# A change to a kernel

A Trainium2 kernel in raw Bass. Each change is traced through the code before it is run; then its result is given, and at the end why.

## The inputs

From the reference program:

~~~python
kernel_name = 'mk_metaformer_d1_conv_nhwc768_r4_6bacf0'
_drawn_inputs = setup_inputs
def setup_inputs(seed: int=0):
    np.random.seed(seed)
    _w = jnp.asarray
    def _rec_inputs():
        import jax
        import jax.numpy as jnp
        _gk = jax.random.key(seed)
        x = -0.0005963 + 1.001 * jax.random.normal(jax.random.fold_in(_gk, 1), (4, 32, 32, 192), jnp.float32)
        return x
    x = _rec_inputs()
    def _L0_conv_setup():
        import jax, jax.numpy as jnp
        import numpy as np
        B, H, W, DIM, HEADS = (4, 32, 32, 192, 12)
        HD = DIM // HEADS
        key = jax.random.key(seed)
        ks = jax.random.split(key, 5)
        return {'x': jax.random.normal(ks[0], (B, H, W, DIM), jnp.float32), 'qkv_w': jax.random.normal(ks[1], (3 * DIM, DIM), jnp.float32) * 0.02, 'qkv_b': jnp.zeros((3 * DIM,), jnp.float32), 'proj_w': jax.random.normal(ks[2], (DIM, DIM), jnp.float32) * 0.02, 'proj_b': jnp.zeros((DIM,), jnp.float32), 'rel_pos_h': jax.random.normal(ks[3], (2 * H - 1, HD), jnp.float32) * 0.02, 'rel_pos_w': jax.random.normal(ks[4], (2 * W - 1, HD), jnp.float32) * 0.02}
    _L0_conv_all = _L0_conv_setup()
    _L0_conv_in = {k: v for k, v in _L0_conv_all.items() if k in ('qkv_w', 'qkv_b', 'proj_w', 'proj_b', 'rel_pos_h', 'rel_pos_w')}
    del _L0_conv_all
    def _L0_ffn_setup():
        import jax, jax.numpy as jnp
        import numpy as np
        NUM_EXPERT = 8
        TOP_K = 1
        key = jax.random.key(seed)
        ks = jax.random.split(key, 6)
        B, S, D, E, F = (8, 512, 192, 8, 469)
        scale = 0.02
        return {'x': jax.random.normal(ks[0], (B, S, D), dtype=jnp.float32), 'Wg': jax.random.normal(ks[1], (E, D), dtype=jnp.float32) * scale, 'bg': jnp.zeros((E,), dtype=jnp.float32), 'W1': jax.random.normal(ks[2], (E, F, D), dtype=jnp.float32) * scale, 'W2': jax.random.normal(ks[3], (E, F, D), dtype=jnp.float32) * scale, 'W3': jax.random.normal(ks[4], (E, D, F), dtype=jnp.float32) * scale}
    _L0_ffn_all = _L0_ffn_setup()
    _L0_ffn_in = {k: v for k, v in _L0_ffn_all.items() if k in ('Wg', 'bg', 'W1', 'W2', 'W3')}
    del _L0_ffn_all
    return {'x': x, 'L0_conv_qkv_w': _L0_conv_in['qkv_w'], 'L0_conv_qkv_b': _L0_conv_in['qkv_b'], 'L0_conv_proj_w': _L0_conv_in['proj_w'], 'L0_conv_proj_b': _L0_conv_in['proj_b'], 'L0_conv_rel_pos_h': _L0_conv_in['rel_pos_h'], 'L0_conv_rel_pos_w': _L0_conv_in['rel_pos_w'], 'L0_ffn_Wg': _L0_ffn_in['Wg'], 'L0_ffn_bg': _L0_ffn_in['bg'], 'L0_ffn_W1': _L0_ffn_in['W1'], 'L0_ffn_W2': _L0_ffn_in['W2'], 'L0_ffn_W3': _L0_ffn_in['W3']}
def setup_inputs(seed=0):
    import zlib
    import numpy as np
    out = dict(_drawn_inputs(seed))
    spreads = {'L0_conv_qkv_b': (0.0, 0.326), 'L0_conv_proj_b': (0.0, 0.1), 'L0_ffn_bg': (0.0, 0.79)}
    factors = {'L0_conv_qkv_w': 8.0,
     'L0_conv_rel_pos_h': 8.0,
     'L0_conv_rel_pos_w': 8.0,
     'L0_ffn_Wg': 3.602,
     'L0_ffn_W1': 3.376,
     'L0_ffn_W2': 3.343,
     'L0_ffn_W3': 3.348}
    for name, (base, spread) in spreads.items():
        noise = np.random.default_rng([zlib.crc32(name.encode()), seed]).standard_normal(out[name].shape)
        drawn = base * np.exp(spread * noise) if base else spread * noise
        out[name] = jnp.asarray(drawn.astype(out[name].dtype))
    for name, factor in factors.items():
        out[name] = (out[name] * factor).astype(out[name].dtype)
    return out
~~~

## The kernel

This version passes the check below. Parts that the changes do not touch are left out, as marked.

~~~python
from contextlib import ExitStack
import concourse.bass as bass
from concourse import mybir
F32 = mybir.dt.float32
F16 = mybir.dt.float16
I32 = mybir.dt.int32
U32 = mybir.dt.uint32
ALU = mybir.AluOpType
ACT = mybir.ActivationFunctionType
AX = mybir.AxisListType.X
P = 128
B, H, W, D = 4, 32, 32, 192
HEADS, HD = 12, 16
N = H * W
T = B * N
TT = T // P
C = D // 2
BH = B * HEADS
HALF = 512
STEPS = T // HALF
TPS = HALF // P
HS = H // 2
KT = N // P
VW = HD + 1
SCALE = HD ** -0.5
EPS_ATT, EPS_FFN = 1e-6, 1e-5
class Shared:
    pass
class Step:
    def __init__(self, n, group, slot, total, known):
        self.n, self.group, self.slot, self.total, self.known = n, group, slot, total, known
    def before(self, k):
        return not self.known or self.n >= k
    def after(self, k):
        return not self.known or self.n + k < self.total
def steps(engine, total, unroll, body):
    groups = total // unroll
    for j in range(unroll):
        body(Step(j, 0, j, total, True))
    if groups > 2:
        with engine.Fori(1, groups - 1) as g:
            for j in range(unroll):
                body(Step(unroll * g + j, g, j, total, False))
    for n in range(max(unroll, unroll * (groups - 1)), total):
        body(Step(n, n // unroll, n % unroll, total, True))
RUN = 4
BANDS = HS // RUN
def by_key(half):
    return half.rearrange("p (h i c) -> p i h c", h=BANDS, i=2)
def as_keys(half):
    return half.rearrange("p (i h c) -> p i h c", h=BANDS, i=2)
def project(nc, g):
    R = 2 * H - 1
    GROUPS = 3
    GH = HEADS // GROUPS
    X_CHUNKS = ((0, 4), (4, 8), (8, 16), (16, 32))
    ROOTS = ((0, 4), (4, 16), (16, 32))
    Q_BASE = (0, 64, 0)
    RING, PER = 4, 4
    QS, QN = H // PER, N // PER
    with ExitStack() as ctx:
        sb = lambda name, shape, dt=F32: ctx.enter_context(nc.sbuf_tensor(name, shape, dt))
        sem = lambda name: ctx.enter_context(nc.semaphore(name))
        w = [sb("qkv_w_top", [P, 3 * D]), sb("qkv_w_tail", [P, 3 * D])]
        w_hi = [sb("w_hi_top", [P, 3 * D], F16), sb("w_hi_tail", [P, 3 * D], F16)]
        w_lo = [sb("w_lo_top", [P, 3 * D], F16), sb("w_lo_tail", [P, 3 * D], F16)]
        bias, bias16 = sb("qkv_bias", [1, 3 * D]), sb("qkv_bias_parts", [P, 3 * D], F16)
        ones = sb("ones_rows", [P, HALF], F16)
        stats = sb("stats", [P, TT, 6])
        mean, shift = sb("mean", [P, TT]), sb("shift", [P, TT])
        var, rstd, tmp = sb("var", [P, TT]), sb("rstd", [P, TT]), sb("tmp", [P, TT])
        warm = sb("warm", [P, 1])
        xn = sb("xn", [P, 2, TPS, D])
        xt = [sb("xt_hi_top", [P, 2, HALF], F16), sb("xt_lo_top", [P, 2, HALF], F16), sb("xt_tail", [P, 2, HALF], F16)]
        table, table_hi, table_lo = sb("table", [P, 2 * R]), sb("table_hi", [P, 2 * R], F16), sb("table_lo", [P, 2 * R])
        head_mask = sb("head_mask", [P, GH])
        t_hi, t_lo = sb("table_blocks_hi", [P, 2, R, GH], F16), sb("table_blocks_lo", [P, 2, R, GH], F16)
        rel_tiles = g.weights[:, 0:2 * B * N].bitcast(F16).rearrange("p (t b n) -> p t b n", t=4, b=B)
        k_tiles = g.weights[:, 2 * B * N:2 * B * N + 4 * HALF].bitcast(F16)
        k_hi, k_lo = (k_tiles[:, 4 * HALF * part:4 * HALF * (part + 1)].rearrange("p (s m n) -> p s m n", s=2, m=2) for part in range(2))
        rel = [[rel_tiles[:, 2 * part + j] for j in range(2)] for part in range(2)]
        stack = g.att_sb[:].rearrange("p t d -> p (t d)").bitcast(F16).rearrange("p (g n) -> p g n", g=GROUPS)
        ps = ctx.enter_context(nc.psum_tensor("project_ps", [P, 8, HALF], F32))
        T_PS, QK_PS, V_PS = 0, 2, 5
        x_loaded = [sem(f"x_loaded{c}") for c in range(len(X_CHUNKS))]
        w_loaded, bias_loaded, ident_loaded, table_loaded = sem("w_loaded"), sem("bias_loaded"), sem("ident_loaded"), sem("table_loaded")
# ... lines 87 to 93 stand in the diff
        v_ready, v_copied = sem("v_ready"), sem("v_copied")
        q_stored = sem("q_stored")
        k_stored = [sem(f"k_stored{j}") for j in range(2)]
        rel_ready, rel_hi_done, rel_lo_done = sem("rel_ready"), sem("rel_hi_done"), sem("rel_lo_done")
        rel_stored = g.rel_stored
        def parts(m):
            return ((0, 64, 0), (64, 128, 1)) if m == 0 else ((0, 64, 2), (64, 128, None)) if m == 1 else ((0, 128, None),)
        PARTS = 5
        def qk_hi_tile(m, at, to, group, n):
            tokens = slice(n * HALF, (n + 1) * HALF)
            if group is not None:
                return stack[at:to, group, tokens]
            return k_hi[at:to, n % 2, m - 1, :]
        def qk_lo_tile(m, at, to, group, n):
            tokens = slice(n * HALF, (n + 1) * HALF)
            if group is not None:
                return stack[64 - at:128 - at, group, tokens]
            return k_lo[at:to, n % 2, m - 1, :]
        def in_order(m, at, to, group):
            product = ps[at:to, QK_PS + m, :]
            if group is None:
                return product
            return product.rearrange("p (i h c) -> p i h c", i=2, h=BANDS)
        def rows_of(tile, group):
            return tile if group is None else tile.rearrange("p (h i c) -> p i h c", i=2, h=BANDS)
        def hi_before(n, m):
            return PARTS * n + (0, 2, 4)[m]
        def product(u, axis):
            at = u % RING * 2
            both = ps[:, at:at + 2, :]
            return both.rearrange("p k (l b q) -> p b q (k l)", l=2, b=B) if axis == 0 else both.rearrange("p k (i c l) -> p c (k i) l", i=4, l=RUN)
        def by_query(tile, axis, quarter):
            if axis == 0:
                return tile[:, :, quarter * QN:(quarter + 1) * QN].rearrange("p b (q l) -> p b q l", l=RUN)
            return tile.rearrange("p b (h w l) -> p (b h) w l", w=W, l=RUN)[:, :, quarter * QS:(quarter + 1) * QS, :]
        def rel_out(u, axis, i):
            at, i = u % RING * 2, i % QS
            if axis:
                return ps[:, at + i // 4, i % 4 * P:(i % 4 + 1) * P]
            h, l = i // RUN, i % RUN
            return ps[:, at + l // 2, l % 2 * QN:(l % 2 + 1) * QN].rearrange("p (b h w) -> p h b w", h=2, w=W)[:, h]
        def store_table(queue, n, part):
            group, axis = n // 2, n % 2
            heads = slice(group * GH, (group + 1) * GH)
            queue.dma_start(g.rel_split[axis, part, :, heads].rearrange("r h b n -> r h (b n)"),
                            rel[part][n % 2][:].rearrange("p b n -> p (b n)")).then_inc(rel_stored[part][n % 2], 16)
        block = ctx.enter_context(nc.Block())
        @block.sync
        def _(sp):
            at, to = X_CHUNKS[0]
            sp.dma_start(g.x_sb[:, at:to, :], g.x_tiles[:, at:to, :]).then_inc(x_loaded[0], 16)
            for c in range(1, len(X_CHUNKS)):
                at, to = X_CHUNKS[c]
                sp.dma_start(g.x_sb[:, at:to, :], g.x_tiles[:, at:to, :]).then_inc(x_loaded[c], 16)
            for r in range(8):
                for axis in range(2):
                    sp.dma_start(table[r * HD:(r + 1) * HD, axis * R:(axis + 1) * R], g.rel_tables[axis]).then_inc(table_loaded, 16)
            sp.dma_start(head_mask[:], g.head_mask_dram).then_inc(table_loaded, 16)
            for n in range(STEPS):
                image, j = n // 2, n % 2
                sp.wait_ge(lo_done, PARTS * n + PARTS)
                half = slice(j * HALF, (j + 1) * HALF)
                for part, tile in enumerate((k_hi, k_lo)):
                    sp.dma_start(g.qk_split[1, part, image * D:image * D + 64, half], tile[64:128, j, 0, :]).then_inc(k_stored[j], 16)
                    sp.dma_start(g.qk_split[1, part, image * D + 64:(image + 1) * D, half], tile[:, j, 1, :]).then_inc(k_stored[j], 16)
                if j:
                    tokens = slice(image * N, (image + 1) * N)
                    for group in range(GROUPS):
                        base = Q_BASE[group]
                        rows = slice(image * D + group * 64, image * D + group * 64 + 64)
                        sp.dma_start(g.qk_split[0, 0, rows, :], stack[base:base + 64, group, tokens]).then_inc(q_stored, 16)
                        sp.dma_start(g.qk_split[0, 1, rows, :], stack[64 - base:128 - base, group, tokens]).then_inc(q_stored, 16)
            for n in range(2 * GROUPS):
                sp.wait_ge(rel_lo_done, PER * (n + 1))
                store_table(sp, n, 1)
                if n == 3:
                    sp.wait_ge(q_stored, 16 * 2 * GROUPS * B)
                    for j in range(2):
                        sp.wait_ge(k_stored[j], 64 * (STEPS // 2))
                        for part in range(2):
                            sp.wait_ge(rel_stored[part][j], 16)
                    load_products(sp, g, 0, 0)
                    load_positions(sp, g, 0, 0)
        @block.gpsimd
        def _(pool):
            nc.gpsimd.memset(ones[:], 1.0).then_inc(ones_set, 1)
            nc.gpsimd.memset(bias16[:], 0.0).then_inc(bias_cleared, 1)
            pool.wait_ge(ones_set, 1)
            pool.wait_ge(bias_cleared, 1)
            nc.gpsimd.memset(g.v_sb[:], 1.0).then_inc(v_sb_ones, 1)
            def normalize(n):
                pool.wait_ge(shift_done, 2 if n < 4 else 3)
                if n >= 2:
                    pool.wait_ge(xt_ps_ready, 2 * n - 2)
                for i in range(TPS):
# ... lines 189 to 194 stand in the diff
            nc.gpsimd.tensor_copy(table_hi[:], table[:]).then_inc(table_chain, 1)
            pool.wait_ge(table_chain, 1)
            nc.gpsimd.tensor_tensor(table_lo[:], table[:], table_hi[:], ALU.subtract).then_inc(table_chain, 1)
            pool.wait_ge(table_chain, 2)
            for h in range(GH):
                for dst, of in ((t_hi, table_hi), (t_lo, table_lo)):
                    nc.gpsimd.tensor_scalar(dst[:, :, :, h], of[:].rearrange("p (a s) -> p a s", a=2), head_mask[:, h:h + 1], None,
                                            ALU.mult).then_inc(blocks_ready, 1)
                if 3 + h < STEPS:
                    normalize(3 + h)
            normalize(STEPS - 1)
            for j in range(B):
                pool.dma_start(g.k_side[j][HD:K_LO, :], g.key_rows_dram[0:2 * HS, :]).then_inc(g.att_consts_loaded, 16)
                pool.dma_start(g.k_side[j][LOWER + HD:ROWS, :], g.key_rows_dram[2 * HS:, :]).then_inc(g.att_consts_loaded, 16)
        @block.vector
        def _(dve):
            def statistics(tiles):
                for t in tiles:
                    for c, (at, _) in enumerate(X_CHUNKS):
                        if t == at:
                            dve.wait_ge(x_loaded[c], 16)
                    nc.vector.bn_stats(stats[:, t, :], g.x_sb[:, t, :]).then_inc(stats_done, 1)
            def roots(call):
                at, to = ROOTS[call]
                dve.wait_ge(stats_done, to)
                inverse_root(nc, dve, stats, mean, var, rstd, shift, tmp, EPS_ATT, chain, root, root_done, shift_done, slice(at, to), call)
            nc.vector.memset(warm[:], 1.0).then_inc(warm_set, 1)
            statistics(range(0, 4))
            roots(0)
# ... lines 224 to 239 stand in the diff
                nc.vector.tensor_tensor(as_keys(xt[1][:, j, :]), by_key(ps[:, T_PS, :]), as_keys(xt[0][:, j, :]),
                                        ALU.subtract).then_inc(xt_lo_ready, 1)
                dve.wait_ge(xt_hi_ready, 2 * n + 2)
                nc.vector.tensor_tensor(as_keys(xt[2][64:128, j, :]), by_key(ps[0:64, T_PS + 1, :]), as_keys(xt[2][0:64, j, :]),
                                        ALU.subtract).then_inc(xt_lo_ready, 1)
            def low_products(n, m):
                if m == 1 and n >= 2:
                    dve.wait_ge(k_stored[n % 2], 64 * (n // 2))
                for i, (at, to, group) in enumerate(parts(m)):
                    dve.wait_ge(hi_done, hi_before(n, m) + i + 1)
# ... lines 250 to 270 stand in the diff
                j, axis = n % 2, n % 2
                dve.wait_ge(rel_hi_done, u + 1)
                if n >= 2:
                    dve.wait_ge(rel_stored[1][j], 16 * (n // 2))
                nc.vector.tensor_tensor(by_query(rel[1][j], axis, quarter), product(u, axis), by_query(rel[0][j], axis, quarter),
                                        ALU.subtract).then_inc(rel_lo_done, 1)
        @block.scalar
        def _(act):
            act.dma_start(w[0][:], g.qkv_wt[0:P, :]).then_inc(w_loaded, 16)
            for half in range(2):
                act.dma_start(w[1][half * 64:half * 64 + 64, :], g.qkv_wt[P:D, :]).then_inc(w_loaded, 16)
            act.dma_start(g.ident[:], g.ident_dram).then_inc(ident_loaded, 16)
            act.dma_start(bias[:], g.qkv_b).then_inc(bias_loaded, 16)
            act.wait_ge(warm_set, 1)
            nc.scalar.activation(warm[:], warm[:], ACT.Sqrt).then_inc(warm_set, 1)
            def take_root(call):
                at, to = ROOTS[call]
                act.wait_ge(root, 2 * call + 1)
                nc.scalar.activation(rstd[:, at:to], var[:, at:to], ACT.Sqrt).then_inc(root_done, 1)
            take_root(0)
            act.wait_ge(w_loaded, 48)
            for half in range(2):
                q_and_v = lambda t: t[:].rearrange("p (a d) -> p a d", a=3)[:, 0:3:2, :]
                nc.scalar.activation(q_and_v(w_hi[half]), q_and_v(w[half]), ACT.Copy).then_inc(w_hi_done, 1)
                nc.scalar.activation(w_hi[half][:, D:2 * D], w[half][:, D:2 * D], ACT.Copy, scale=SCALE).then_inc(w_hi_done, 1)
            act.wait_ge(bias_loaded, 16)
            act.wait_ge(bias_cleared, 1)
            q_and_v = lambda t: t[0:1, :].rearrange("p (a d) -> p a d", a=3)[:, 0:3:2, :]
            nc.scalar.activation(q_and_v(bias16), q_and_v(bias), ACT.Copy).then_inc(bias_hi_done, 1)
            nc.scalar.activation(bias16[0:1, D:2 * D], bias[:, D:2 * D], ACT.Copy, scale=SCALE).then_inc(bias_hi_done, 1)
            def high_tokens(n):
                j = n % 2
                if n >= 2:
                    act.wait_ge(v_ready, 2 * n - 2)
                act.wait_ge(xt_ps_ready, 2 * n + 1)
                nc.scalar.activation(as_keys(xt[0][:, j, :]), by_key(ps[:, T_PS, :]), ACT.Copy).then_inc(xt_hi_ready, 1)
                act.wait_ge(xt_ps_ready, 2 * n + 2)
                nc.scalar.activation(as_keys(xt[2][0:64, j, :]), by_key(ps[0:64, T_PS + 1, :]), ACT.Copy).then_inc(xt_hi_ready, 1)
            def high_products(n, m):
                act.wait_ge(qk_ready, 3 * n + m + 1)
                if m == 1 and n >= 2:
                    act.wait_ge(k_stored[n % 2], 64 * (n // 2))
# ... lines 313 to 323 stand in the diff
                if n == 0:
                    high_tokens(1)
                if n == 0:
                    act.wait_ge(v_sb_ones, 1)
                for i in range(2):
                    act.wait_ge(v_ready, 2 * n + i + 1)
                    tiles = g.v_sb[:, n // 2 * HEADS:(n // 2 + 1) * HEADS, n % 2 * 4 + 2 * i:n % 2 * 4 + 2 * i + 2, 0:HD]
# ... lines 331 to 337 stand in the diff
                j, axis = n % 2, n % 2
                act.wait_ge(rel_ready, u + 1)
                if n >= 2:
                    act.wait_ge(rel_stored[0][j], 16 * (n // 2))
                    act.wait_ge(rel_lo_done, PER * (n - 1))
                nc.scalar.activation(by_query(rel[0][j], axis, quarter), product(u, axis), ACT.Copy).then_inc(rel_hi_done, 1)
                if quarter == PER - 1:
                    act.wait_ge(rel_hi_done, u + 1)
                    store_table(act, n, 0)
        @block.tensor
        def _(pe):
            def transposes(n):
                j = n % 2
                if n == 0:
                    pe.wait_ge(xn_first, TPS)
                else:
                    pe.wait_ge(xn_next, TPS * n)
                    pe.wait_ge(xt_lo_ready, 2 * n)
                for i in range(TPS):
                    last = nc.tensor.transpose(ps[:, T_PS, i * P:(i + 1) * P], xn[:, j, i, 0:P], g.ident[:])
                last.then_inc(xt_ps_ready, 1)
                for i in range(TPS):
                    last = nc.tensor.transpose(ps[0:64, T_PS + 1, i * P:(i + 1) * P], xn[:, j, i, P:D], g.ident[:])
                last.then_inc(xt_ps_ready, 1)
            def passes(n):
                j = n % 2
                return ((w_hi[0], xt[0][:, j]), (w_lo[0], xt[0][:, j]), (w_hi[0], xt[1][:, j]), (w_lo[1], xt[2][:, j]), (w_hi[1], xt[2][:, j]))
            def products(n, m):
# ... lines 366 to 374 stand in the diff
                    if n:
                        pe.wait_ge(v_copied, 2 * n + i - 1)
                    for t in range(2):
                        out = ps[:, V_PS + i, t * D:(t + 1) * D]
                        keys = slice((2 * i + t) * P, (2 * i + t + 1) * P)
                        for k, (weights, tokens) in enumerate(passes(n)):
                            nc.tensor.matmul(out, tokens[:, keys], weights[:, 2 * D:3 * D], start=(k == 0), stop=False)
                        last = nc.tensor.matmul(out, ones[:, 0:P], bias16[:, 2 * D:3 * D], start=False, stop=True)
# ... lines 383 to 391 stand in the diff
                if 1 <= n < STEPS - 1:
                    transposes(n + 1)
                products(n, 1)
                products(n, 2)
                if n == 0:
                    transposes(1)
                values(n)
            pe.wait_ge(blocks_ready, 2 * GH)
            pe.wait_ge(lo_done, PARTS * STEPS)
            pe.wait_ge(v_copied, 2 * STEPS)
            for u in range(2 * GROUPS * PER):
                n, quarter = u // PER, u % PER
                group, axis = n // 2, n % 2
                if u >= RING:
                    pe.wait_ge(rel_lo_done, u - RING + 1)
                image = stack[:, group, :].rearrange("p (b h w l) -> p b h w l", b=B, w=W, l=RUN)
                for i in range(quarter * QS, (quarter + 1) * QS):
                    queries = image[:, :, i // RUN, :, i % RUN] if axis == 0 else image[:, :, :, i, :]
                    out = rel_out(u, axis, i)
                    rows = slice(H - 1 - i, 2 * H - 1 - i)
                    high, low = (t[:, axis, rows, :].rearrange("p s h -> p (s h)") for t in (t_hi, t_lo))
                    nc.tensor.matmul(out, high, queries, start=True, stop=False)
                    last = nc.tensor.matmul(out, low, queries, start=False, stop=True)
                last.then_inc(rel_ready, 1)
def load_products(sp, g, head, slot):
    q, k, inc = g.q_side[slot], g.k_side[slot], g.loaded[slot]
    copies = lambda ap, times: ap.rearrange("r (o n) -> r o n", o=1).broadcast_to([HD, times, N])
    q_hi, q_lo, k_hi, k_lo = (g.qk_split[i, part, bass.ds(slot * D + head * HD, HD), :] for i in range(2) for part in range(2))
    for at, src in ((0, k_hi), (K_LO, k_lo), (LOWER, k_hi)):
        sp.dma_start(k[at:at + HD, :], src).then_inc(inc, 16)
    sp.dma_start(q[K_LO:K_LO + HD, :, :], copies(q_hi, 4)).then_inc(inc, 16)
    for i in range(2):
        for at, src in ((0, (q_hi, q_lo)[i]), (LOWER, (q_lo, q_hi)[i])):
            sp.dma_start(q[at:at + HD, 2 * i:2 * i + 2, :], copies(src, 2)).then_inc(inc, 16)
def load_positions(sp, g, head, slot):
    q, inc = g.q_side[slot], g.loaded[slot]
    for i in range(2):
        quarters = slice(2 * i, 2 * i + 2)
        for part in range(2):
            at = LOWER if part != i else 0
            rows, cols = (g.rel_split[axis, part, :, head, slot, :].rearrange("(a r) n -> r a n", a=2) for axis in range(2))
            sp.dma_start(q[at + HD:at + HD + HS, quarters, :], rows[:, i:i + 1, :].broadcast_to([HS, 2, N])).then_inc(inc, 16)
            sp.dma_start(q[at + HD + HS:at + HD + 2 * HS, quarters, :], cols).then_inc(inc, 16)
K_LO = HD + 2 * HS
LOWER = 64
MAX_ROW = LOWER + HD + 2 * HS
ROWS = MAX_ROW + 1
LOADS = 16
def attention(nc, g):
    SLOTS = B
    QUARTERS = 4
    QN = N // QUARTERS
    PAIR_TILES = KT // 2
    GROUP = 4
    RING = 2 * GROUP
    BANKS = 3
    MAX_AT, TURNED_AT, TURN = 8, 13, 2 * KT + 2
    HIGH = HD + 2 * HS
    with ExitStack() as ctx:
        sb = lambda name, shape, dt=F32: ctx.enter_context(nc.sbuf_tensor(name, shape, dt))
        sem = lambda name: ctx.enter_context(nc.semaphore(name))
        q_side, k_side, loaded, consts_loaded = g.q_side, g.k_side, g.loaded, g.att_consts_loaded
        values = [sb(f"values{j}", [P, KT, 2 * HD]) for j in range(SLOTS)]
        probs = sb("probs", [P, RING, HALF])
        neg_max = sb("neg_max", [P, 2, KT], F16)
        max_copies = sb("max_copies", [P, 2, QUARTERS, KT], F16)
        max_rows = sb("max_rows", [QUARTERS * KT, 2, P], F16)
        ident16 = g.ident16
        out_t = sb("out_t", [P, QN])
        recip = sb("recip", [P, KT])
        max_ps = [ctx.enter_context(nc.psum_tensor(f"max_ps{i}", [P, N], F32)) for i in range(2)]
        ring_ps = [ctx.enter_context(nc.psum_tensor(f"ring_ps{i}", [P, HALF], F32)) for i in range(BANKS)]
        out_ps = ctx.enter_context(nc.psum_tensor("out_ps", [P, QN], F32))
        turned_ps, max_t_ps = ring_ps[TURNED_AT % BANKS][:, 0:2 * P], ring_ps[MAX_AT % BANKS][0:QUARTERS * KT, 0:P]
        zeroed = sem("values_zeroed")
        ident_cast = sem("ident_cast")
        max_loaded = [sem(f"max_loaded{j}") for j in range(SLOTS)]
        values_ready = sem("values_ready")
        raw_ready, tile_max = sem("raw_ready"), sem("tile_max")
        max_repeated, max_t_ready, max_copied = sem("max_repeated"), sem("max_t_ready"), sem("max_copied")
# ... lines 472 to 511 left out
        def _(pool):
# ... lines 513 to 534 left out
            def split_tail(c):
                whole = g.weights[:, c * FP:c * FP + F]
                split_step(nc.gpsimd.tensor_copy(g.w_tail[:, c, 0:F], whole))
                split_step(nc.gpsimd.tensor_tensor(g.w_tail[TAIL:2 * TAIL, c, 0:F], whole[TAIL:2 * TAIL, :], g.w_tail[TAIL:2 * TAIL, c, 0:F], ALU.subtract))
            def split_top(c):
                whole = g.weights[:, (c + 1) * FP:(c + 1) * FP + F]
                split_step(nc.gpsimd.tensor_copy(g.w_top[:, c, 0, 0:F], whole))
                split_step(nc.gpsimd.tensor_tensor(g.w_top[:, c, 1, 0:F], whole, g.w_top[:, c, 0, 0:F], ALU.subtract))
# ... lines 543 to 547 left out
            def load_tail(c):
                for half in range(2):
                    pool.dma_start(g.weights[half * TAIL:(half + 1) * TAIL, c * FP:c * FP + F],
# ... lines 551 to 562 left out
            def split_output(e):
# ... lines 564 to 567 left out
                split_step(nc.gpsimd.tensor_tensor(w3_parts[:, 1], w3_whole[:], w3_parts[:, 0], ALU.subtract))
# ... lines 569 to 714 left out
        def _(dve):
# ... lines 716 to 720 left out
            def normalize(n, at, j, reused):
# ... lines 722 to 729 left out
                nc.vector.tensor_tensor(dst, by_tile[:, :, :, 0:HD], by, ALU.mult).then_inc(att_done, 1)
# ... lines 731 to 745 left out
EXPERTS, F = 8, 469
# ... lines 747 to 757 left out
S = 3
R = 2 * S
def gate(nc, g):
# ... lines 761 to 766 left out
    with ExitStack() as ctx:
        sb = lambda name, shape, dt=F32: ctx.enter_context(nc.sbuf_tensor(name, shape, dt))
        sem = lambda name: ctx.enter_context(nc.semaphore(name))
        w, wg = g.proj_w, g.gate_w
        at = [sb("at_top", [C, 2, HALF]), sb("at_bottom", [C + 1, 2, HALF])]
# ... lines 772 to 784 left out
        experts_loaded, ones_set, rows_zeroed, warmed = sem("experts_loaded"), sem("gate_ones"), sem("rows_zeroed"), sem("warmed")
# ... lines 786 to 794 left out
        def wait_normalized(engine, s):
            if s < STEPS - 1:
# ... lines 797 to 800 left out
        def _(sp):
# ... lines 802 to 810 left out
            for b in range(STEPS + LAG + 1):
                if b < STEPS:
# ... lines 813 to 815 left out
            sp.wait_ge(x1_stored, 16 * STEPS)
            for j in range(SLOTS):
                sp.wait_ge(tn_stored[j], 16 * len(range(j, STEPS, SLOTS)))
            sp.wait_ge(experts_loaded, 16 * (EXPERTS // 2))
        @block.gpsimd
        def _(pool):
            nc.gpsimd.memset(g.slot_rows[:], 0.0).then_inc(rows_zeroed, 1)
            pool.wait_ge(rows_zeroed, 1)
            def normalize(s):
# ... lines 825 to 828 left out
                for i in range(TPS):
                    t = TPS * s + i
                    last = nc.gpsimd.tensor_scalar(tn[:, s % SLOTS, i, :], g.x_sb[:, t, :], rstd[:, t:t + 1], shift[:, t:t + 1], ALU.mult, ALU.add)
# ... lines 832 to 836 left out
            for b in range(2, STEPS + LAG + 1):
                if b >= LAG + 1:
                    double_tails(b - LAG - 1)
                if b - 2 < STEPS - 1:
                    normalize(b - 2)
        @block.tensor
        def _(pe):
# ... lines 844 to 884 left out
            pe.wait_ge(ones_set, 1)
            for b in range(STEPS + LAG + 2):
                if b + 1 < STEPS:
                    turn_attention(b + 1)
                if b < STEPS:
                    project_out(b)
                if LAG + 1 <= b < STEPS + LAG + 1:
# ... lines 892 to 897 left out
        def _(act):
            act.wait_ge(ones_set, 2)
# ... lines 900 to 906 left out
            def take_root(r):
                first, last = ROOTS[r]
                act.wait_ge(root, 2 * r + 1)
                tiles = slice(TPS * first, TPS * last)
                nc.scalar.activation(rstd[:, tiles], var[:, tiles], ACT.Sqrt).then_inc(root_done, 1)
# ... lines 912 to 924 left out
            for b in range(STEPS + LAG + 1):
                if b + 1 < STEPS:
                    copy_attention(b + 1)
                if b - 1 in ended:
                    take_root(ended[b - 1])
                if LAG <= b < STEPS + LAG:
# ... lines 931 to 934 left out
        def _(dve):
            nc.vector.memset(at[1][C:C + 1, :, :], 1.0).then_inc(ones_set, 1)
            nc.vector.memset(warm[:], 1.0).then_inc(ones_set, 1)
# ... lines 938 to 942 left out
            nc.vector.tensor_tensor(w16[0][:, EXPERTS:], g.gate_w[0][:], w16[0][:, 0:EXPERTS], ALU.subtract).then_inc(gate_split, 1)
            nc.vector.tensor_tensor(w16[1][TAIL:P, 0:EXPERTS], g.gate_w[1][TAIL:P, :], w16[1][TAIL:P, EXPERTS:], ALU.subtract).then_inc(gate_split, 1)
# ... lines 945 to 956 left out
            def split_low(s):
                dve.wait_ge(tn_hi_done, s + 1)
                both = parts[:, s % SLOTS]
                nc.vector.tensor_tensor(both[:, :, 1, 0:D], tn[:, s % SLOTS], both[:, :, 0, 0:D], ALU.subtract).then_inc(tn_lo_done, 1)
            def take_root(r):
                first, last = ROOTS[r]
                dve.wait_ge(stats_done, TPS * last)
                inverse_root(nc, dve, stats, mean, var, rstd, shift, tmp, EPS_FFN, chain, root, root_done, shift_done,
                             tiles=slice(TPS * first, TPS * last), calls=r)
            for b in range(STEPS + LAG + 1):
                if LAG + 1 <= b < STEPS:
                    split_low(b - LAG - 1)
                if b < STEPS:
                    residual(b)
                if b in ended:
                    take_root(ended[b])
                if b == STEPS - 1:
                    split_low(b - LAG)
                    s = STEPS - 1
# ... lines 976 to 978 left out
                    for i in range(TPS):
                        t = TPS * s + i
                        nc.vector.tensor_scalar(tn[:, s % SLOTS, i, :], g.x_sb[:, t, :], rstd[:, t:t + 1], shift[:, t:t + 1],
                                                ALU.mult, ALU.add).then_inc(last_ready, 1)
                if b > STEPS:
                    split_low(b - LAG - 1)
            dve.wait_ge(gate_ready, STEPS)
            by_part = g_ps[:].rearrange("p (t q e) -> p t q e", q=2, e=EXPERTS)
            bias = g.gate_w[2][:].rearrange("p (o e) -> p o e", o=1).broadcast_to([P, TT, EXPERTS])
            nc.vector.tensor_tensor(g.gates[:], by_part[:, :, 0, :], bias, ALU.add).then_inc(gate_copied, 1)
# ... lines 989 to 995 left out
def inverse_root(nc, dve, stats, mean, var, rstd, shift, tmp, eps, chain, root, root_done, shift_done, tiles=slice(0, TT), calls=0):
# ... lines 997 to 999 left out
    tt(tmp, stats[:, :, 1], stats[:, :, 4], ALU.subtract).then_inc(chain, 1)
# ... lines 1001 to 1003 left out
    stt(tmp, tmp, 0.25, tmp, ALU.mult, ALU.mult).then_inc(chain, 1)
    dve.wait_ge(chain, LINKS * calls + 4)
    stt(var, var, 1.0 / D, tmp, ALU.mult, ALU.add).then_inc(root, 1)
# ... lines 1007 to 1010 left out
    tt(tmp, rstd, rstd, ALU.mult).then_inc(chain, 1)
    dve.wait_ge(chain, LINKS * calls + 6)
    stt(tmp, tmp, -0.5, var, ALU.mult, ALU.mult).then_inc(chain, 1)
    dve.wait_ge(chain, LINKS * calls + 7)
    stt(rstd, tmp, 1.5, rstd, ALU.add, ALU.mult).then_inc(root, 1)
    dve.wait_ge(root, 2 * calls + 2)
    stt(shift, mean, -0.5, rstd, ALU.mult, ALU.mult).then_inc(shift_done, 1)
ROUTE_TABLES = {"tri": [P, P], "ones": [P, P], "expert": [P, EXPERTS, TT], "run": [P, EXPERTS, TT], "fills": [P, EXPERTS, T // FT],
                "tile_no": [P, FFN_TILES, EXPERTS], "group_no": [P, TT, SG], "lane_no": [P, P], "tile": [P, TT], "lane_of": [P, 1]}
def route(nc, g):
# ... lines 1021 to 1023 left out
    with ExitStack() as ctx:
        sb = lambda name, shape, dt=F32: ctx.enter_context(nc.sbuf_tensor(name, shape, dt))
        sem = lambda name: ctx.enter_context(nc.semaphore(name))
# ... lines 1027 to 1029 left out
        over, tiles, ends, before = sb("over", [P, E, FULL]), sb("tiles", [P, E]), sb("ends", [P, E]), sb("before_", [P, E])
# ... lines 1031 to 1057 left out
        def _(dve):
# ... lines 1059 to 1067 left out
            then(nc.vector.tensor_scalar(cand[:], cand[:], -float(E), None, ALU.mult))
# ... lines 1069 to 1076 left out
            then(nc.vector.tensor_tensor_scan(flat(upto), flat(run), flat(total), 0.0, ALU.mult, ALU.add))
            then(nc.vector.tensor_tensor(over[:], upto[:, :, TT - 1:TT].broadcast_to([P, E, FULL]), fills[:], ALU.is_gt))
            then(nc.vector.tensor_reduce(tiles[:], over[:], AX, ALU.add))
            then(nc.vector.tensor_tensor_scan(ends[:], run[:, 0, 1:E + 1], tiles[:], 0.0, ALU.mult, ALU.add))
            then(nc.vector.tensor_tensor(before[:], ends[:], tiles[:], ALU.subtract))
            then(nc.vector.tensor_scalar(before[:], before[:], float(FT), None, ALU.mult))
            then(nc.vector.tensor_tensor(place[:], upto[:], total[:], ALU.subtract))
            then(nc.vector.tensor_tensor(place[:], place[:], wide(before[:], TT), ALU.add))
            then(nc.vector.tensor_tensor(flat(place), count_ps[:, 0:E * TT], flat(place), ALU.add))
            then(nc.vector.tensor_tensor(place[:], place[:], hot[:], ALU.mult))
# ... lines 1087 to 1090 left out
            then(nc.vector.scalar_tensor_tensor(lane[:], group[:], -float(P), slot_f[:], ALU.mult, ALU.add))
            nc.vector.tensor_tensor(in_group[:], group_no[:], wide(group[:], SG), ALU.is_equal).then_inc(group_ready, 1)
            dve.wait_ge(group_ready, 1)
            nc.vector.tensor_tensor(by_group[:, :, 0, :], in_group[:], wide(tile[:], SG), ALU.mult).then_inc(group_scaled, 1)
# ... lines 1095 to 1103 left out
            then(nc.vector.tensor_scalar(vacant[:], found_ps[:, 0:SG], 0.0, float(T + P), ALU.is_equal, ALU.mult))
            then(nc.vector.scalar_tensor_tensor(vacant[:], found_ps[:, 0:SG], float(P), vacant[:], ALU.mult, ALU.add))
            then(nc.vector.scalar_tensor_tensor(found[:], found_ps[:, SG:2 * SG], -float(P), vacant[:], ALU.add, ALU.add))
            then(nc.vector.tensor_copy(g.slot_token[:], found[:]))
def experts(nc, g):
    with ExitStack() as ctx:
        sb = lambda name, shape, dt=F32: ctx.enter_context(nc.sbuf_tensor(name, shape, dt))
        sem = lambda name: ctx.enter_context(nc.semaphore(name))
# ... lines 1112 to 1225 left out
        def _(dve):
# ... lines 1227 to 1244 left out
            def step(s):
# ... lines 1246 to 1252 left out
                nc.vector.tensor_tensor(hid[:, j].rearrange("p k t -> p (k t)"), h_ps[j][1][:],
                                        act_sb[:, j].rearrange("p k t -> p (k t)"), ALU.mult).then_inc(hid_done, 1)
# ... lines 1255 to 1258 left out
                nc.vector.tensor_tensor(flat(hid_lo), flat(hid), flat(hid_hi), ALU.subtract).then_inc(hid_lo_done, 1)
# ... lines 1260 to 1277 left out
    for c, (at, size) in enumerate(CHUNKS):
# ... lines 1279 to 1370 left out
~~~

## The check

Each version is built for the chip and then run in the instruction-level simulator with its race detector on. The run must end, and the outputs must be finite and agree with the reference within bounds. A version can fail by a data race, a semaphore race, a deadlock, NaN or inf, wrong values, a read of memory that it has not written, or a refusal by the build. The simulator fills memory that was never written with NaN and refuses most reads of bytes that still belong to an earlier tile.

## Change 1, to the kernel above

~~~diff
--- before.py
+++ after.py
@@ -87,7 +87,7 @@
         stats_done, chain, root, root_done = sem("stats_done"), sem("att_chain"), sem("att_root"), sem("att_root_done")
         warm_set, shift_done, w_hi_done, w_split = sem("warm_set"), sem("shift_done"), sem("w_hi_done"), sem("w_split")
         bias_cleared, bias_hi_done, bias_split, v_sb_ones = sem("bias_cleared"), sem("bias_hi_done"), sem("bias_split"), sem("v_sb_ones")
-        ones_set = sem("ones_set")
+        ones_set, k_scaled = sem("ones_set"), sem("k_scaled")
         table_chain, blocks_ready = sem("table_chain"), sem("blocks_ready")
         xn_first, xn_next, xt_ps_ready, xt_hi_ready, xt_lo_ready = sem("xn_first"), sem("xn_next"), sem("xt_ps_ready"), sem("xt_hi_ready"), sem("xt_lo_ready")
         qk_ready, hi_done, lo_done = sem("qk_ready"), sem("hi_done"), sem("lo_done")
@@ -189,6 +189,19 @@
                     t = n * TPS + i
                     nc.gpsimd.tensor_scalar(xn[:, n % 2, i, :], g.x_sb[:, t, :], rstd[:, t:t + 1], shift[:, t:t + 1],
                                             ALU.mult, ALU.add).then_inc(xn_next, 1)
+            for half in range(2):
+                pool.wait_ge(w_hi_done, 2 * half + 2)
+                q_and_v = lambda t: t[:].rearrange("p (a d) -> p a d", a=3)[:, 0:3:2, :]
+                nc.gpsimd.tensor_tensor(q_and_v(w_lo[half]), q_and_v(w[half]), q_and_v(w_hi[half]), ALU.subtract).then_inc(w_split, 1)
+                nc.gpsimd.tensor_scalar(w[half][:, D:2 * D], w[half][:, D:2 * D], SCALE, None, ALU.mult).then_inc(k_scaled, 1)
+                pool.wait_ge(k_scaled, half + 1)
+                nc.gpsimd.tensor_tensor(w_lo[half][:, D:2 * D], w[half][:, D:2 * D], w_hi[half][:, D:2 * D], ALU.subtract).then_inc(w_split, 1)
+            pool.wait_ge(bias_hi_done, 2)
+            nc.gpsimd.tensor_tensor(bias16[32:33, 0:D], bias[:, 0:D], bias16[0:1, 0:D], ALU.subtract).then_inc(bias_split, 1)
+            nc.gpsimd.tensor_scalar(bias[:, D:2 * D], bias[:, D:2 * D], SCALE, None, ALU.mult).then_inc(k_scaled, 1)
+            pool.wait_ge(k_scaled, 3)
+            nc.gpsimd.tensor_tensor(bias16[32:33, D:2 * D], bias[:, D:2 * D], bias16[0:1, D:2 * D], ALU.subtract).then_inc(bias_split, 1)
+            nc.gpsimd.tensor_tensor(bias16[32:33, 2 * D:3 * D], bias[:, 2 * D:3 * D], bias16[0:1, 2 * D:3 * D], ALU.subtract).then_inc(bias_split, 1)
             normalize(1)
             normalize(2)
             pool.wait_ge(table_loaded, 16 * (2 * 8 + 1))
@@ -224,16 +237,6 @@
             dve.wait_ge(shift_done, 1)
             for i in range(TPS):
                 nc.vector.tensor_scalar(xn[:, 0, i, :], g.x_sb[:, i, :], rstd[:, i:i + 1], shift[:, i:i + 1], ALU.mult, ALU.add).then_inc(xn_first, 1)
-            for half in range(2):
-                dve.wait_ge(w_hi_done, 2 * half + 2)
-                q_and_v = lambda t: t[:].rearrange("p (a d) -> p a d", a=3)[:, 0:3:2, :]
-                nc.vector.tensor_tensor(q_and_v(w_lo[half]), q_and_v(w[half]), q_and_v(w_hi[half]), ALU.subtract).then_inc(w_split, 1)
-                nc.vector.scalar_tensor_tensor(w_lo[half][:, D:2 * D], w[half][:, D:2 * D], SCALE, w_hi[half][:, D:2 * D],
-                                               ALU.mult, ALU.subtract).then_inc(w_split, 1)
-            dve.wait_ge(bias_hi_done, 2)
-            nc.vector.tensor_tensor(bias16[32:33, 0:D], bias[:, 0:D], bias16[0:1, 0:D], ALU.subtract).then_inc(bias_split, 1)
-            nc.vector.scalar_tensor_tensor(bias16[32:33, D:2 * D], bias[:, D:2 * D], SCALE, bias16[0:1, D:2 * D], ALU.mult, ALU.subtract).then_inc(bias_split, 1)
-            nc.vector.tensor_tensor(bias16[32:33, 2 * D:3 * D], bias[:, 2 * D:3 * D], bias16[0:1, 2 * D:3 * D], ALU.subtract).then_inc(bias_split, 1)
             def low_tokens(n):
                 j = n % 2
                 dve.wait_ge(xt_hi_ready, 2 * n + 1)
@@ -250,21 +253,19 @@
                     nc.vector.tensor_tensor(rows_of(qk_lo_tile(m, at, to, group, n), group), in_order(m, at, to, group),
                                             rows_of(qk_hi_tile(m, at, to, group, n), group), ALU.subtract).then_inc(lo_done, 1)
             low_tokens(0)
-            statistics(range(4, 8))
+            statistics(range(4, 16))
+            roots(1)
             for n in range(STEPS):
                 low_products(n, 0)
-                if n == 0:
-                    statistics(range(8, 16))
-                    roots(1)
-                elif n + 1 < STEPS:
+                if 1 <= n < STEPS - 1:
                     low_tokens(n + 1)
                 low_products(n, 1)
                 low_products(n, 2)
                 if n == 0:
                     low_tokens(1)
-                if 1 <= n <= 2:
-                    statistics(range(8 * n + 8, 8 * n + 16))
-                if n == 2:
+                if n < 2:
+                    statistics(range(8 * n + 16, 8 * n + 24))
+                if n == 1:
                     roots(2)
             for u in range(2 * GROUPS * PER):
                 n, quarter = u // PER, u % PER
@@ -313,11 +314,10 @@
                 for at, to, group in parts(m):
                     nc.scalar.activation(rows_of(qk_hi_tile(m, at, to, group, n), group), in_order(m, at, to, group), ACT.Copy).then_inc(hi_done, 1)
             high_tokens(0)
+            take_root(1)
             for n in range(STEPS):
                 high_products(n, 0)
-                if n == 0:
-                    take_root(1)
-                elif n + 1 < STEPS:
+                if 1 <= n < STEPS - 1:
                     high_tokens(n + 1)
                 high_products(n, 1)
                 high_products(n, 2)
@@ -331,7 +331,7 @@
                     nc.scalar.activation(tiles.rearrange("p h t d -> p t h d"),
                                          ps[:, V_PS + i, 0:2 * D].rearrange("p (t h d) -> p t h d", t=2, h=HEADS),
                                          ACT.Copy).then_inc(v_copied, 1)
-                if n == 2:
+                if n == 1:
                     take_root(2)
             for u in range(2 * GROUPS * PER):
                 n, quarter = u // PER, u % PER
@@ -366,9 +366,13 @@
                 if n:
                     pe.wait_ge(lo_done, hi_before(n - 1, m) + len(parts(m)))
                 for k, (weights, tokens) in enumerate(passes(n)):
+                    if n == 0 and m == 0 and k in (1, 3):
+                        pe.wait_ge(w_split, k + 1)
                     if m == 0 and k == 2:
                         pe.wait_ge(xt_lo_ready, 2 * n + 2)
                     nc.tensor.matmul(ps[:, QK_PS + m, :], weights[:, m * P:(m + 1) * P], tokens, start=(k == 0), stop=False)
+                if n == 0 and m == 0:
+                    pe.wait_ge(bias_split, 3)
                 nc.tensor.matmul(ps[:, QK_PS + m, :], bias16[:, m * P:(m + 1) * P], ones[:], start=False, stop=True).then_inc(qk_ready, 1)
             def values(n):
                 for i in range(2):
@@ -383,9 +387,7 @@
                     last.then_inc(v_ready, 1)
             pe.wait_ge(ident_loaded, 16)
             transposes(0)
-            pe.wait_ge(w_split, 4)
             pe.wait_ge(ones_set, 1)
-            pe.wait_ge(bias_split, 3)
             for n in range(STEPS):
                 pe.wait_ge(xt_hi_ready, 2 * n + 2)
                 products(n, 0)
~~~

### Trace

1. The hunks in order.
- H1 adds the semaphore `k_scaled`.
- H2 puts the low-part split of `w` and `bias` on GpSimd, ahead of `normalize(1)`. It touches `w`, `w_hi`, `w_lo`, `bias`, `bias16`, `w_split`, `bias_split`, `k_scaled`; the K columns of `w` and `bias` are now scaled in place.
- H3 removes that split from VectorE, with its waits on `w_hi_done` and `bias_hi_done`.
- H4 reorders VectorE: `statistics(range(4, 16))` and `roots(1)` come before the loop; tiles 16 to 31 run at n=0,1; `roots(2)` at n=1.
- H5 and H6 move ScalarE's `take_root(1)` before the loop and `take_root(2)` to n=1.
- H7 adds TensorE waits on `w_split` (k=1, k=3) and `bias_split` inside `products(0, 0)`.
- H8 drops the same waits in front of TensorE's loop.

2. H2, weight operands. Are they legal on GpSimd? `w`, `w_hi`, `w_lo` are SBUF tensors of `[P, 3 * D]`; both inputs and the output start at partition 0 and span 128. No PSUM operand appears. GpSimd already runs `tensor_tensor(table_lo[:], table[:], table_hi[:], ALU.subtract)` with one F32 and one F16 input, and `tensor_scalar(..., None, ALU.mult)`. The constant `SCALE` is 16 ** -0.5 = 0.25, a power of two, so the scaling is exact and `w*0.25 - w_hi` equals the old fused result.

3. H2, in-place write to `w[half][:, D:2 * D]`. ScalarE reads those bytes in the second activation of each half. `w_hi_done` counts 1, 2 for half 0 and 3, 4 for half 1, and `pool.wait_ge(w_hi_done, 2 * half + 2)` waits for 2 and 4, so the read is complete before the write. The neighbour on GpSimd, the `q_and_v` subtract, reads columns 0:192 and 384:576, disjoint from 192:384. The read of the scaled columns follows `pool.wait_ge(k_scaled, half + 1)`: values 1 and 2. The load of `w` is covered through `act.wait_ge(w_loaded, 48)`.

4. H2, bias. `pool.wait_ge(bias_hi_done, 2)` follows both ScalarE copies into `bias16[0:1]`, including the read of `bias[:, D:2 * D]`, so the in-place scale is ordered; `k_scaled` reaches 3 only from that scale, since 1 and 2 were waited on earlier. The write to `bias16[32:33]` follows the memset through `pool.wait_ge(bias_cleared, 1)`. Both inputs start at partition 0 and the output starts at partition 32, one channel. Is that shift legal on GpSimd? The Trainium skill, GPSIMD Engine Reference, states that core k owns partitions 16k to 16k+15 for ordinary compute and that for `tensor_tensor` each core works on its native 16 partitions. Partition 0 belongs to core 0 and partition 32 to core 2. The same page lists no build check for this, and the Trainium skill does not say whether the build refuses such an operand. The two inputs share a start partition, so the input-partition check has nothing to refuse. This stays an open risk that the printed lines do not close.

5. Semaphore counts on `w_split`. GpSimd increments: half 0 q/v gives 1, half 0 K gives 2, half 1 gives 3 and 4. TensorE waits for 2 at k=1 and 4 at k=3. Can different increments meet the wait for 2? The half 0 K subtract and the half 1 q/v subtract have only `pool.wait_ge(w_hi_done, 4)` between them, which is not a wait on `w_split`. The Trainium skill, TensorE page, gives GpSimd as strict FIFO per Q7 core, and an instruction completes when all eight cores are done. Every core finishes its share of the earlier instruction first, so the second increment is the half 0 K subtract. The wait for 4 and `bias_split` 3 are full counts.

6. H7 and H8, who reads what. `passes`: k=0 `w_hi[0]`, k=1 `w_lo[0]`, k=2 `w_hi[0]`, k=3 `w_lo[1]`, k=4 `w_hi[1]`. k=1 follows `w_split` 2, which covers both writes of `w_lo[0]`; k=3 follows `w_split` 4, which also implies `w_hi_done` 4 for k=4. k=0 now runs with no `w_split` wait. Who orders its read of `w_hi[0]`? TensorE waits `xt_hi_ready` 2, raised by `high_tokens(0)` on ScalarE, two activations issued after the `w_hi` copies. ScalarE's queue is strict FIFO by the Trainium skill, PSUM — Partial Sum Buffer. A further chain through VectorE is gone: H3 removed `dve.wait_ge(w_hi_done, ...)`. The order therefore rests on completion of later instructions on the writing engine, four or more instructions behind the write. That is the thinnest edge in the change, but it is a semaphore from the same FIFO engine. The bias matmul follows `bias_split` 3; m=1, m=2 and `values(0)` come later on TensorE, behind all these waits.

7. H3, waits lost on VectorE. After the removal VectorE touches none of `w`, `w_hi`, `w_lo`, `bias`, `bias16`. `low_tokens` keeps its own `xt_hi_ready` waits. Nothing else depended on the two removed waits.

8. H4 to H6, statistics. Tiles run 0-3, 4-15, 16-23 (n=0), 24-31 (n=1), in order, so `stats_done` 16 and 32 match `ROOTS`. Chunk waits fire at t=0, 4, 8, 16. `roots(1)` needs `take_root(1)`, which needs `root` 3 from inside `roots(1)`. ScalarE reaches it after `high_tokens(0)`, which needs only `transposes(0)`, `ident_loaded` and `xn_first`. No cycle; `shift_done` reaches 2.

9. Deadlock at n=0. GpSimd's split needs ScalarE's copies only, all before `high_tokens(0)`. `products(0, 0..2)` then run; `transposes(1)` needs `xn_next` 4 from `normalize(1)` (`shift_done` 2) and `xt_lo_ready` 2. ScalarE: `high_products(0, m)`, `high_tokens(1)`, value copies. VectorE: `low_products(0, m)`, `low_tokens(1)`, statistics. All can be met.

10. Deadlock at n=1. VectorE reaches `roots(2)` after `low_tokens(2)` and `low_products(1, 2)`. `transposes(2)` needs `xn_next` 8 from `normalize(2)`, which waits `shift_done` 2 and `xt_ps_ready` 2. ScalarE reaches `take_root(2)` after `v_ready` 4 from `values(1)`, which waits `v_copied` 1 and 2 and nothing from VectorE beyond n=1. `roots(2)` completes and `shift_done` is 3. `normalize(3)` needs 2, `normalize(4)` to `normalize(7)` need 3, now earlier than before. Trips n=2 to 7 are unchanged.

11. Shared statistics buffers. `roots(2)` writes `rstd[:, 16:32]` and `shift[:, 16:32]` while `normalize(3)` may read tiles 12 to 15: disjoint columns. `roots(1)` writes 4:16 after VectorE's own reads of 0:4. The slicing at the head of `inverse_root` is left out. The calls keep the order 0, 1, 2, so the `chain` and `root` counts hold.

12. Weighing. No certain fault was found. First in time, and only possible, is a build refusal of the GpSimd subtract that reads partition 0 and writes `bias16[32:33]`. Second, also only possible, is a race report on the k=0 read of `w_hi[0]`, closed by `pe.wait_ge(xt_hi_ready, 2 * n + 2)`. The riskiest new data access, the in-place scale of `w`, is closed by `pool.wait_ge(w_hi_done, 2 * half + 2)` and `pool.wait_ge(k_scaled, half + 1)`. The version is expected to pass, with the partition shift as the main doubt.

Verdict before the run: it passes the check (chance of passing: 64 in 100).

### Result

The version failed with a data race.

~~~text
RaceCondition: Serialization hazard (Pool instruction with Q7 core 2 writing SBUF partitions 32-47 then Pool instruction with Q7 core 0 writing SBUF partitions 32-47): the earlier instruction is Pool instruction #14 and engine Pool is only synchronized with Pool instructions through #13 when the current instruction issues; two Q7 cores both reading, or both writing, the same 16 SBUF partitions at the same time can corrupt data and hang the Pool engine (seen on trn2 hardware). Make the Pool engine wait for the earlier instruction's completion before it issues the current one.
Earlier instruction:
I-188 :  PL TensorTensor wait:S[k_scaled]>=2 out=[dt.float16@w_lo_tail_set+192:[[576, 128], [1, 192]]] in=[dt.float32@qkv_w_tail_set+192:[[576, 128], [1, 192]], dt.float16@w_hi_tail_set+192:[[576, 128], [1, 192]]] op=AluOpType.subtract  update:S[w_split]++1
Current instruction:
I-190 :  PL TensorTensor wait:S[bias_hi_done]>=2 out=[dt.float16@qkv_bias_parts_set+18432:[[576, 1], [1, 192]]] in=[dt.float32@qkv_bias_set:[[576, 1], [1, 192]], dt.float16@qkv_bias_parts_set:[[576, 1], [1, 192]]] op=AluOpType.subtract  update:S[bias_split]++1
~~~

## Trying a fix

Both instructions in the message are GpSimd ones. #14, I-188, is the half 1 K subtract: it starts at partition 0, so core 2 writes partitions 32-47, and it raises `w_split` to 4. I-190 writes `bias16[32:33, 0:D]`; cores are counted from the operand's start partition, so core 0 writes there. GpSimd has waited for `k_scaled` 2, which is #13, and for ScalarE's `bias_hi_done`, but not for #14. Moving the bias split from VectorE set this off. The same slip stands at its end: core 0 still writes partition 32 when `normalize(1)` lets core 2 write `xn` there, and `shift_done` does not count GpSimd's work. A repair needs a wait at each change of core: `w_split` 4 before the bias subtracts and `bias_split` 3 after them.

~~~diff
--- before.py
+++ after.py
@@ -198,4 +198,5 @@
                 nc.gpsimd.tensor_tensor(w_lo[half][:, D:2 * D], w[half][:, D:2 * D], w_hi[half][:, D:2 * D], ALU.subtract).then_inc(w_split, 1)
             pool.wait_ge(bias_hi_done, 2)
+            pool.wait_ge(w_split, 4)
             nc.gpsimd.tensor_tensor(bias16[32:33, 0:D], bias[:, 0:D], bias16[0:1, 0:D], ALU.subtract).then_inc(bias_split, 1)
             nc.gpsimd.tensor_scalar(bias[:, D:2 * D], bias[:, D:2 * D], SCALE, None, ALU.mult).then_inc(k_scaled, 1)
@@ -203,4 +204,5 @@
             nc.gpsimd.tensor_tensor(bias16[32:33, D:2 * D], bias[:, D:2 * D], bias16[0:1, D:2 * D], ALU.subtract).then_inc(bias_split, 1)
             nc.gpsimd.tensor_tensor(bias16[32:33, 2 * D:3 * D], bias[:, 2 * D:3 * D], bias16[0:1, 2 * D:3 * D], ALU.subtract).then_inc(bias_split, 1)
+            pool.wait_ge(bias_split, 3)
             normalize(1)
             normalize(2)
~~~

Four subtracts raise `w_split` to 4 and three raise `bias_split` to 3, all earlier on GpSimd, so both waits are met and neither can deadlock. Within the bias block every instruction works on core 0 alone, so no further change of core is left there. The data and the TensorE counts stay as they were. The remaining risk is a fault hidden so far, such as TensorE's k=0 read of `w_hi[0]` resting on `xt_hi_ready`, or the reordered statistics; both look ordered. Chance of passing: 86 in 100.

The patched version passed the check.

The run confirms that `w_split` 4 in front of the bias subtracts closes the reported pair and that both waits are met; the patched version was not run on a chip. The patch cures the fault and keeps the split on GpSimd. It gives up the overlap of the Q7 cores at both ends of the bias block. The wait for `bias_split` 3 rests on the code, as no run tested it alone.

## Why change 1 failed

The rule comes from the message: two Q7 cores must not both read, or both write, the same 16 SBUF partitions at once, even in different tensors. In the original kernel no Q7 core ran these subtracts, which protected them: VectorE did. On trn2 such a meeting has been seen to corrupt data and hang the engine, as the message says; whether the cores meet depends on timing, and this version was not run on a chip.

The trace in hindsight. Step 4 reached the line but asked only "Is that shift legal on GpSimd?", and step 12 ranked it as "a build refusal". The build accepted it. Step 4 never looked at the instruction in front, the 128-partition subtract into `w_lo`. It did not ask whether writes to different tensors on one queue need an order, and passed over the warning on the page it cited, the Trainium skill's GPSIMD Engine Reference, that the cores run ahead of each other. Its fixed map, "Partition 0 belongs to core 0 and partition 32 to core 2", is false for this operand, whose cores are counted from its own start partition.

Step 10 also ends on a false sentence, "Trips n=2 to 7 are unchanged": trip n=2 lost the statistics of tiles 24 to 31 and `roots(2)` on VectorE and `take_root(2)` on ScalarE, all moved to earlier trips; the patched version has the same moves and passed, so no fault came of it. The counts in steps 3 and 5 hold. The second doubt, the k=0 read of `w_hi[0]` behind `xt_hi_ready`, also stands in the patched version, where the check did not object.

To carry over. When a compute instruction moves to GpSimd, count the Q7 cores of each operand from that operand's start partition. Check the GpSimd instructions before and after it for another core that reads the 16 partitions it reads, or writes those it writes, in any tensor. Between such a pair, look for a wait that covers the completion of the earlier instruction.
